# A change to a kernel

A Trainium2 kernel in raw Bass. Each change is traced through the code before it is run; then its result is given, and at the end why.

## The inputs

From the reference program:

~~~python
kernel_name = 'mk_xattn_ffn_d1_seqx_r4_129f37'
~~~

The reference program's inputs, by name, type and shape:

~~~text
x: float32 [4, 512, 512]
ctx_1024: float32 [4, 512, 256]
L0_xattn_Wq: float32 [128, 256]
L0_xattn_bq: float32 [128]
L0_xattn_Wk: float32 [128, 256]
L0_xattn_bk: float32 [128]
L0_ffn_gate_cp: float32 [8134]
L0_ffn_up_cp: float32 [8134]
L0_ffn_down_cp: float32 [8134]
~~~

## The kernel

This version passes the check below. Parts that the changes do not touch are left out, as marked.

~~~python
import numpy as np
import concourse.bass as bass
from concourse import mybir
from contextlib import ExitStack
BF16 = mybir.dt.np(mybir.dt.bfloat16)
B, TOK, HID, CTX, DK, INTER = 4, 512, 512, 256, 128, 2048
NCTRL = int(INTER * HID / 128.9)
STEP = (NCTRL - 1) / (INTER * HID - 1)
PERIOD = 1 / STEP
P = 128
NT = HID // P
CLS = 4
MT = INTER // P
G_NODES = 4 * CLS + 1
G_FN = 2 * G_NODES
G_K = 3 * G_FN
TAPS = 8
POWERS = 4
WROWS = TAPS * POWERS
# ... lines 20 to 25 left out
D_LIVE = 64
BLK = P // CLS
SHIFT = 7
STRIP = CLS * 2 * BLK
# ... lines 30 to 51 left out
def control(k):
    return np.clip(k, 0, NCTRL - 1)
def cell_residual(pos, left, right, knot):
    inside = (knot > left) & (knot < right)
    knot = np.where(inside, knot, right)
# ... lines 57 to 62 left out
def gate_layout():
    start = np.arange(INTER) * HID * STEP
    first = PERIOD * (1 - (start - np.floor(start)))
# ... lines 66 to 81 left out
    rows = np.stack([[np.flatnonzero((cls == a) & (down == w)) for w in range(CLS)] for a in range(CLS)])
    knot = np.rint(start + (offset + turn) * STEP).astype(np.int64)
    return nodes, cell, hidden, rows, knot, start
def blocks(w):
    return slice(w, w + 2) if w + 1 < CLS else slice(0, CLS, CLS - 1)
def constants():
    nodes, cell, hidden, rows, knot, start = gate_layout()
    c, at = {}, {}
    tiles = rows.transpose(1, 0, 2).reshape(MT, P)
    u = basis_at(hidden.astype(float), nodes)[0].reshape(CLS, P, G_FN)
    c["g_basis"] = np.tile(u.transpose(1, 0, 2)[:, :, None], (1, 1, 3, 1)).reshape(P, CLS * G_K).astype(np.float32)
# ... lines 93 to 99 stand in the diff
    pick = np.zeros((2, 2, 2, 32, CLS, 2, P))
    r2, r3 = np.zeros((P, INTER)), np.zeros((P, INTER))
    for a in range(CLS):
# ... lines 103 to 107 left out
        i = rows[a].ravel()
        place = ((knot[i] + (cell[h] // CLS)[:, None]) - start[i]) * PERIOD
# ... lines 110 to 163 left out
    return c, at, hidden, tiles
def xattn_spline_ffn_kernel(nc: bass.Bass, d, out: bass.AP):
# ... lines 166 to 168 left out
    with ctx:
        def sb(name, shape, dt, stack=ctx):
            return stack.enter_context(nc.sbuf_tensor(name, shape, dt))
        def sem(name):
            return ctx.enter_context(nc.semaphore(name))
# ... lines 174 to 180 stand in the diff
        eps = sb("eps", [P, NT], f32)
        ones = sb("ones", [P, 1, 1], f32)
        gu_r = [sb(f"{n}_r", [P, CLS, CLS * P], f32r) for n in ("gate", "up")]
        gu_v = [sb(f"{n}_v", [G_K, MT, P], f32r) for n in ("gate", "up")]
        d_v = sb("d_v", [P, 2, HID], f32r)
        d_u = sb("d_u", [P, MT, 2, P], f32r)
        ctxT = sb("ctxT", [P, CTX // P, TOK], f32)
        qk = sb("qk", [P, 2, TOK], f32)
        x = sb("x", [P, NT, HID], f32)
        xT = sb("xT", [P, NT, TOK], f32)
        xh = sb("xh", [P, NT, TOK], f32r)
        xl = sb("xl", [P, NT, TOK], f32r)
        prob = sb("prob", [P, NT, TOK], f32)
        ph = sb("ph", [P, NT, TOK], f32r)
        pl = sb("pl", [P, NT, TOK], f32r)
# ... lines 196 to 198 left out
        bst1, bst2 = sb("bst1", [P, NT, 6], f32), sb("bst2", [P, NT, 6], f32)
        mv1, mv2 = sb("mv1", [P, NT, 2], f32), sb("mv2", [P, NT, 2], f32)
# ... lines 201 to 211 stand in the diff
        win_h, win_hl = (sb(n, [P, INTER], bf16, prep) for n in ("win_h", "win_hl"))
# ... lines 213 to 219 stand in the diff
        again = ExitStack()
        sb("pad2", [P, MT * STRIP + 2 * CLS * G_K + 4 * HID + INTER], f32, again)
        rd3 = sb("rd3", [P, MT * STRIP], fp16, again)
        rd2 = sb("rd2", [P, MT * STRIP], fp16, again)
        again.close()
        d_r = sb("d_r", [P, MT, STRIP], f32r)
        ih = sb("ih", [P, MT, TOK], f32r)
        xres = sb("xres", [P, NT, HID], f32)
        inter = sb("inter", [P, 3, TOK], f32)
# ... lines 229 to 234 stand in the diff
            return row.rearrange("p (g r l) -> p g r l", g=CLS, r=CLS)[:, :, blocks(w)]
        def live(part, w):
            first, n = 2 * w, 16 if w + 1 < CLS else 15
            row = d_u[:, CLS * w:CLS * (w + 1), part]
            if w + 1 < CLS:
                return row.rearrange("p m (q e) -> p m q e", e=8)[:, :, :, first:first + 4]
            return row[:, :, first:first + 8 * n].rearrange("p m (q e) -> p m q e", e=8)[:, :, :, 0:4]
        def live_basis(w):
            n = 16 if w + 1 < CLS else 15
            return basis_f[:, CLS * w:CLS * (w + 1), 0:4 * n].rearrange("p m (q e) -> p m q e", e=4)
        def in_tiles(psum):
            return psum[0:G_K, :].rearrange("p (w n) -> p w n", w=CLS)
        bank = [ctx.enter_context(nc.psum_tensor(f"bank{n}", [P, 512], f32)) for n in range(8)]
        gbank, ubank, obank = bank[0:2], bank[2:4], bank[0:4]
        zgbank, zdbank = bank[4], bank[5]
        abank = bank[6:8]
        names = """wqk_in bqk_in ident_in basis_in ctx_in x_in xt_in win_in pick_in power_in coef_in r_in rd_in dnode_in dbasis_in
            knot_in out_stored
            consts_set du_zero win_hi win_split power_done node_mm node_hi node_done
            jump_sums jump_k2 jump_c jump_d jump_hi jump_split res_mm res_mul res_done
# ... lines 255 to 264 stand in the diff
            for t in range(2):
                st.softmax(0, t)
# ... lines 267 to 272 left out
                st.softmax(0, t)
            for r in range(2):
                st.spread(r)
            st.residual(0)
            st.scale(0)
            for u in range(2):
                st.node_weights(u)
            st.spread(2)
            st.residual(1)
            for t in range(2):
# ... lines 283 to 310 left out
            st.xm(0, 2)
# ... lines 312 to 315 left out
            st.xm(0, 3)
            st.jumps()
            for r in range(8, 10):
                st.spread(r)
# ... lines 320 to 325 stand in the diff
            st.spread(10)
            st.cast_t(0, 1)
# ... lines 328 to 342 left out
            st.spread(15)
            for r in range(14, 16):
# ... lines 345 to 389 stand in the diff
            st.gate_up(b, 14)
# ... lines 391 to 396 stand in the diff
                st.softmax(a, 0)
                st.energy(a, 0)
            st.down_basis(b, 13)
            if a is not None:
# ... lines 401 to 451 left out
        def program(eng, st):
            attention_only(st)
            with eng.Fori(0, B - 1) as b:
                ffn(st, b, b + 1)
            ffn(st, B - 1)
        block = ctx.enter_context(nc.Block())
        @block.sync
# ... lines 459 to 471 stand in the diff
            load(r3g[:], "g_r3", "r_in")
            load(power[:], "g_power", "power_in")
            load(coef[:].rearrange("p u a n -> p u (a n)"), "g_coef", "coef_in")
            load(g_low[:], "g_low", "coef_in")
            load(ident[:], "ident", "ident_in")
            sp.dma_start(xT[:], d["xT"][0]).then_inc(s["xt_in"], 16)
            sp.dma_start(x[:], d["x"][0]).then_inc(s["x_in"], 16)
# ... lines 479 to 487 stand in the diff
            def store(b, t):
                sp.wait_ge(s["out_added"], NT * b + t + 1)
                sp.dma_start(out[bass.ds(b, 1), t].rearrange("a p n -> (a p) n"), xres[:, t]).then_inc(s["out_stored"], 16)
            def fetch(src, b):
                return d[src][bass.ds(b, 1)].rearrange("a p t n -> (a p) t n")
            def batch(b, more):
                sp.wait_ge(s["xn2_done"], NT * (b + 1))
                sp.wait_ge(s["x1_kept"], b + 1)
                sp.dma_start(x[:], fetch("x", b + 1)).then_inc(s["x_in"], 16)
# ... lines 497 to 503 stand in the diff
            sp.wait_ge(s["qk_mm"], 2)
            sp.dma_start(ctxT[:], d["ctxT"][1]).then_inc(s["ctx_in"], 16)
            with sp.Fori(0, B - 2) as b:
                batch(b, True)
            batch(B - 2, False)
            for t in range(NT):
                store(B - 1, t)
            sp.wait_ge(s["out_stored"], 16 * NT * B + 1)
        @block.scalar
        def _(act):
            class Stages:
                def constants():
                    pass
                def split_windows(a):
                    c = slice(a * HID, (a + 1) * HID)
                    act.wait_ge(s["win_in"], 5 * 16)
                    nc.scalar.activation(win_h[:, c], win[:, c], ACT.Copy).then_inc(s["win_hi"], 1)
                def qk(b):
                    for n in range(2):
# ... lines 523 to 531 stand in the diff
                    pass
# ... lines 533 to 539 stand in the diff
                    pass
                def scale(b):
# ... lines 542 to 548 left out
                def split_prob(b, t):
                    act.wait_ge(s["pT_mm"], NT * b + t + 1)
                    nc.scalar.activation(ph[:, t], abank[t % 2][:], ACT.Copy).then_inc(s["ph_done"], 1)
                def split_x(b):
# ... lines 553 to 555 left out
                    nc.scalar.activation(xh[:], xT[:], ACT.Copy).then_inc(s["xh_done"], 1)
                def powers(a):
                    pass
                def node_weights(u):
                    n, a = u // CLS, u % CLS
                    act.wait_ge(s["node_mm"], u + 1)
                    nc.scalar.activation(gu_v[n][:, a:MT:CLS], in_tiles(bank[4 + u % 2]), ACT.Copy).then_inc(s["node_hi"], 1)
                def down_nodes():
                    act.wait_ge(s["dtap_sum"], 2)
                    nc.scalar.activation(d_v[:, 0], d_coef[:, 0], ACT.Copy).then_inc(s["dv_hi"], 1)
                def jump_inputs():
                    act.wait_ge(s["knot_in"], 32)
                    nc.scalar.activation(knots[:, 2], knots[:, 2], ACT.Copy, scale=0.75).then_inc(s["jump_k2"], 1)
                def jumps():
                    for k in range(2):
                        act.wait_ge(s["jump_d"], k + 1)
                        nc.scalar.activation(jump[k], (ja, jb)[k], ACT.Copy).then_inc(s["jump_hi"], 1)
                def down_factors():
                    act.wait_ge(s["dbasis_in"], 16)
                    act.wait_ge(s["du_zero"], 1)
                    for w in range(CLS):
                        nc.scalar.activation(live(0, w), live_basis(w), ACT.Copy).then_inc(s["du_hi"], 1)
                def xm(b, t):
                    pass
                def add_xm(b, t):
# ... lines 581 to 593 stand in the diff
                    act.wait_ge(s["zg_mm"], b + 1)
                    if isinstance(b, int) and b == 0 or not isinstance(b, int):
                        act.wait_ge(s["res_done"], RES)
                        act.wait_ge(s["du_done"], CLS)
                        act.wait_ge(s["dv_done"], 1)
                    nc.scalar.activation(zg[:], zgbank[0:G_K, :], ACT.Copy).then_inc(s["zg_hi"], 1)
                def gate_up(b, m):
                    pass
                def activate(b, m):
                    act.wait_ge(s["g_mm"], MT * b + m + 1)
# ... lines 604 to 619 stand in the diff
            V = nc.vector
            class Stages:
                def constants():
                    V.memset(eps[:], EPS)
                    V.memset(ones[:], 1.0).then_inc(s["out_stored"], 1)
                    V.memset(neghalf[:], -0.5).then_inc(s["consts_set"], 1)
                def split_windows(a):
                    c = slice(a * HID, (a + 1) * HID)
# ... lines 628 to 634 stand in the diff
                        last = V.bn_stats(bst1[:, t], x[:, t])
                    last.then_inc(s["stats1"], 1)
                    dve.wait_ge(s["consts_set"], 1)
                    dve.wait_ge(s["stats1"], b + 1)
                    for t in range(NT):
                        last = V.bn_aggr(mv1[:, t], bst1[:, t])
                    last.then_inc(s["mv1_done"], 1)
                def mean_shift(b):
                    dve.wait_ge(s["rstd1_done"], b + 1)
                    V.scalar_tensor_tensor(nmr1[:], mv1[:, :, 0], -1.0, rstd1[:], ALU.mult, ALU.mult).then_inc(s["nmr_done"], 1)
                def energy(b, t):
                    pass
                def softmax(b, t):
                    dve.wait_ge(s["energy_mm"], NT * b + t + 1)
                    V.tensor_reduce(nmax[:, t:t + 1], abank[t % 2][:], AX.X, ALU.max, negate=True).then_inc(s["max_done"], 1)
                def scale(b):
                    dve.wait_ge(s["exp_done"], NT * (b + 1))
                    V.reciprocal(rinv[:], rsum[:]).then_inc(s["rinv_done"], 1)
                    dve.wait_ge(s["rinv_done"], b + 1)
                    for t in range(NT):
                        V.tensor_scalar(prob[:, t], prob[:, t], rinv[:, t:t + 1], None, ALU.mult).then_inc(s["prob_done"], 1)
                def spread(r):
                    pass
                def residual(r):
# ... lines 659 to 666 left out
                    for k, part in enumerate((r2g, r3g) if r < 2 * CLS else (rd2, rd3)):
                        V.tensor_tensor(prod2[:, r % 2, k], bank[2 * (r % 2) + k][:], part[:, n * HID:(n + 1) * HID], ALU.mult).then_inc(s["res_mul"], 1)
                def prob_t(b, t):
# ... lines 670 to 678 stand in the diff
                def node_weights(u):
                    n, a = u // CLS, u % CLS
# ... lines 681 to 684 left out
                    V.scalar_tensor_tensor(part, part.bitcast(f32), g_low[:, 1:2], in_tiles(bank[4 + u % 2]), ALU.mult, ALU.add).then_inc(s["node_done"], 1)
                def down_nodes():
                    dve.wait_ge(s["dtap_mul"], 4)
                    V.tensor_tensor(d_coef[:, 0:2], d_coef[:, 0:2], d_coef[:, 2:4], ALU.add).then_inc(s["dtap_sum"], 1)
                    dve.wait_ge(s["dtap_sum"], 1)
                    V.tensor_tensor(d_coef[:, 0], d_coef[:, 0], d_coef[:, 1], ALU.add).then_inc(s["dtap_sum"], 1)
                    dve.wait_ge(s["dtap_sum"], 2)
                    dve.wait_ge(s["dv_hi"], 1)
                    V.tensor_tensor(d_v[:, 1], d_coef[:, 0], d_v[:, 0].bitcast(f32), ALU.subtract).then_inc(s["dv_done"], 1)
                def jump_inputs():
                    pass
                def jumps():
                    dve.wait_ge(s["jump_sums"], 4)
                    V.scalar_tensor_tensor(ja, jb, 2.0, ja, ALU.mult, ALU.add).then_inc(s["jump_d"], 1)
# ... lines 699 to 703 left out
                    for k in range(2):
                        dve.wait_ge(s["jump_hi"], k + 1)
                        V.tensor_tensor(jump[k][HALF:P], (ja, jb)[k][HALF:P], jump[k][HALF:P], ALU.subtract).then_inc(s["jump_split"], 1)
                def down_factors():
                    for w in range(CLS):
                        dve.wait_ge(s["du_hi"], w + 1)
                        V.tensor_tensor(live(1, w), live_basis(w), live(0, w).bitcast(f32), ALU.subtract).then_inc(s["du_done"], 1)
                def xm(b, t):
                    pass
                def add_xm(b, t):
                    dve.wait_ge(s["xm_scaled"], NT * b + t + 1)
                    V.tensor_tensor(x[:, t], x[:, t], xm_[:, t % 2], ALU.add).then_inc(s["x1_added"], 1)
                    dve.wait_ge(s["x1_added"], NT * b + t + 1)
                    V.bn_stats(bst2[:, t], x[:, t]).then_inc(s["stats2"], 1)
                    dve.wait_ge(s["consts_set"], 1)
                    dve.wait_ge(s["stats2"], NT * b + t + 1)
                    V.bn_aggr(mv2[:, t], bst2[:, t]).then_inc(s["mv2_done"], 1)
                    if t:
                        normalise(b, t - 1)
# ... lines 723 to 730 stand in the diff
                    dve.wait_ge(s["zg_hi"], b + 1)
                    V.scalar_tensor_tensor(zg[:], zg[:].bitcast(f32), g_low[:, 0:1], zgbank[0:G_K, :], ALU.mult, ALU.add).then_inc(s["zg_done"], 1)
                def gate_up(b, m):
                    pass
                def activate(b, m):
# ... lines 736 to 743 stand in the diff
                    dve.wait_ge(s["zd_hi"], b + 1)
                    V.tensor_tensor(zd[:, 1], zdbank[:], zd[:, 0].bitcast(f32), ALU.subtract).then_inc(s["zd_done"], 1)
                def down(b, t, tiles):
                    pass
                def down_tail(b, t):
                    dve.wait_ge(s["out_mm"], NT * b + t + 1)
                    dve.wait_ge(s["x1_kept"], b + 1)
                    V.tensor_tensor(xres[:, t], xres[:, t], obank[t][:], ALU.add).then_inc(s["out_added"], 1)
            def normalise(b, t):
                dve.wait_ge(s["rstd2_done"], NT * b + t + 1)
                V.tensor_scalar(xn2[:, t], x[:, t], mv2[:, t, 0:1], rstd2[:, t:t + 1], ALU.subtract, ALU.mult).then_inc(s["xn2_done"], 1)
            xm_ = xm
            program(dve, Stages)
        @block.gpsimd
        def _(pool):
            G = nc.gpsimd
            class Stages:
                def constants():
                    G.memset(d_u[:].bitcast(f32), 0.0).then_inc(s["du_zero"], 1)
                def split_windows(a):
# ... lines 764 to 769 stand in the diff
                    G.tensor_tensor(ve1[:], mv1[:, :, 1], eps[:], ALU.add).then_inc(s["ve1_done"], 1)
# ... lines 771 to 782 left out
                def residual(r):
                    pool.wait_ge(s["res_mul"], 2 * r + 2)
                    if r < 2 * CLS:
                        dst = gu_r[r // CLS][:, r % CLS]
# ... lines 787 to 792 stand in the diff
                    pass
# ... lines 794 to 797 left out
                def powers(a):
                    if a == 0:
                        pool.wait_ge(s["win_in"], 5 * 16)
                        pool.wait_ge(s["power_in"], 16)
                    c = slice(a * HID, (a + 1) * HID)
                    G.tensor_tensor(power[:, c], power[:, c], win[0:2 * WROWS, c], ALU.mult).then_inc(s["power_done"], 1)
# ... lines 804 to 822 left out
                def xm(b, t):
                    pass
                def add_xm(b, t):
                    pool.wait_ge(s["mv2_done"], NT * b + t + 1)
                    G.tensor_tensor(ve2[:, t:t + 1], mv2[:, t, 1:2], eps[:, t:t + 1], ALU.add).then_inc(s["ve2_done"], 1)
                    pool.wait_ge(s["ve2_done"], NT * b + t + 1)
                    G.tensor_tensor(rstd2[:, t:t + 1], ve2[:, t:t + 1], neghalf[:, t:t + 1], ALU.pow).then_inc(s["rstd2_done"], 1)
# ... lines 830 to 833 left out
                def project(b):
                    pool.wait_ge(s["res_done"], RES)
                    pool.wait_ge(s["du_done"], CLS)
                    pool.wait_ge(s["dv_done"], 1)
                    pool.wait_ge(s["x1_added"], NT * (b + 1))
                    pool.wait_ge(s["out_stored"], 16 * NT * b + 1)
                    G.tensor_tensor(xres[:], x[:], ones[:].broadcast_to([P, NT, HID]), ALU.mult).then_inc(s["x1_kept"], 1)
# ... lines 841 to 846 stand in the diff
                    G.tensor_tensor(il[:, m % 2], inter[:, m % 3], ih[:, m].bitcast(f32), ALU.subtract).then_inc(s["il_done"], 1)
# ... lines 848 to 857 left out
        def _(pe):
            mm = nc.tensor.matmul
            class Stages:
                def constants():
                    pe.wait_ge(s["wqk_in"], 2 * 16)
# ... lines 863 to 882 stand in the diff
                    pass
# ... lines 884 to 887 left out
                def spread(r):
# ... lines 889 to 896 left out
                    for k in range(2):
                        dst = bank[2 * (r % 2) + k]
                        if r < 2 * CLS:
                            c = slice(r % CLS * HID, (r % CLS + 1) * HID)
                            last = mm(dst[:], pick[:, r // CLS, r % CLS, k], win_hl[:, c], start=True, stop=True)
                        else:
                            for n in range(2):
                                m = 2 * (r - 2 * CLS) + n
                                last = mm(dst[:, n * STRIP:(n + 1) * STRIP], spread_[:, m], in_blocks(jump[k], m // CLS), start=True, stop=True)
                    last.then_inc(s["res_mm"], 1)
                def prob_t(b, t):
# ... lines 908 to 912 left out
                    for m in range(NT):
                        last = nc.tensor.transpose(abank[t % 2][:, m * P:(m + 1) * P], prob[:, m, t * P:(t + 1) * P], ident[:])
# ... lines 915 to 937 left out
                def xm(b, t):
# ... lines 939 to 944 left out
                    for n in range(NT):
                        mm(abank[t % 2][:], xh[:, n, c], ph[:, n], start=n == 0, stop=False)
                        mm(abank[t % 2][:], xh[:, n, c], pl[:, n], start=False, stop=False)
                        last = mm(abank[t % 2][:], xl[:, n, c], ph[:, n], start=False, stop=n == NT - 1)
                    last.then_inc(s["xm_mm"], 1)
                def add_xm(b, t):
                    pass
                def norm_t(b, t):
                    if t == 0:
# ... lines 954 to 971 stand in the diff
                    if m == 0:
                        pe.wait_ge(s["zg_done"], b + 1)
                        pe.wait_ge(s["xn2r_done"], NT * (b + 1))
                        pe.wait_ge(s["res_done"], RES)
                        pe.wait_ge(s["du_done"], CLS)
                        pe.wait_ge(s["dv_done"], 1)
                    for n, (dst, read) in enumerate(((gbank, "silu_done"), (ubank, "mult_done"))):
                        if m >= 2:
                            pe.wait_ge(s[read], MT * b + m - 1)
                        mm(dst[m % 2][:], gu_r[n][:, a, w * P:(w + 1) * P], xn2r[:, a], start=True, stop=False)
# ... lines 982 to 987 stand in the diff
                        pe.wait_ge(s["zd_done"], b)
                    pe.wait_ge(s["ih_done"], MT * b + m + 1)
                    mm(zdbank[:], d_u[:, m, 0], ih[:, m], start=m == 0, stop=False)
                    mm(zdbank[:], d_u[:, m, 1], ih[:, m], start=False, stop=False)
                    pe.wait_ge(s["il_done"], MT * b + m + 1)
                    mm(zdbank[:], d_u[:, m, 0], il[:, m % 2], start=False, stop=m == MT - 1).then_inc(s["zd_mm"], 1)
                def down_split(b):
                    pass
                def down(b, t, tiles):
                    if t == 0:
                        if tiles[0] == 0:
                            pe.wait_ge(s["silu_done"], MT * b + MT - 1)
                        pe.wait_ge(s["ih_done"], MT * b + tiles[-1] + 1)
                    if t == 1:
                        pe.wait_ge(s["mult_done"], MT * (b + 1))
                    for m in tiles:
                        mm(in_blocks(obank[t][:], m // CLS), ih[:, m, t * P:(t + 1) * P], d_r[:, m], start=m == 0, stop=False, skip_group_check=True)
                def down_tail(b, t):
                    if t == 0:
                        pe.wait_ge(s["zd_done"], b + 1)
                    for z, v in ((0, 0), (0, 1), (1, 0)):
                        last = mm(obank[t][:], zd[:, z, t * P:(t + 1) * P], d_v[:, v], start=False, stop=(z, v) == (1, 0), skip_group_check=True)
                    last.then_inc(s["out_mm"], 1)
            qk_, spread_ = qk, spread
            program(pe, Stages)
def kernel(x, ctx_1024, L0_xattn_Wq, L0_xattn_bq, L0_xattn_Wk, L0_xattn_bk, L0_ffn_gate_cp, L0_ffn_up_cp, L0_ffn_down_cp):
    import concourse.bacc as bacc
    from concourse.bass_utils import run_bass_kernel_spmd
    c, at, hidden, _ = constants()
    x, ctx_1024, wq, bq, wk, bk, gate, up, down = (np.asarray(a) for a in (
        x, ctx_1024, L0_xattn_Wq, L0_xattn_bq, L0_xattn_Wk, L0_xattn_bk, L0_ffn_gate_cp, L0_ffn_up_cp, L0_ffn_down_cp))
    x, context = x[:, :, hidden], ctx_1024[:, hidden]
    def tiled(a):
        return a.reshape(*a.shape[:-2], -1, P, a.shape[-1]).swapaxes(-3, -2)
# ... lines 1022 to 1027 stand in the diff
    nc = bacc.Bacc("TRN2", target_bir_lowering=False, num_devices=1)
    d = {k[3:]: nc.dram_tensor(k, v.shape, mybir.dt.from_np(v.dtype), kind="ExternalInput").ap() for k, v in arrays.items()}
    out = nc.dram_tensor("out", (B, NT, P, HID), mybir.dt.float32, kind="ExternalOutput").ap()
# ... lines 1031 to 1033 left out
    return np.ascontiguousarray(got.reshape(B, TOK, HID)[:, :, back])
~~~

## The check

Each version is built for the chip and then run in the instruction-level simulator with its race detector on. The run must end, and the outputs must be finite and agree with the reference within bounds. A version can fail by a data race, a semaphore race, a deadlock, NaN or inf, wrong values, a read of memory that it has not written, or a refusal by the build. The simulator fills memory that was never written with NaN and refuses most reads of bytes that still belong to an earlier tile.

## Change 1, to the kernel above

~~~diff
--- before.py
+++ after.py
@@ -93,7 +93,7 @@
     part = np.arange(G_K) // G_FN
     c["g_low"] = np.stack([-1.0 * (part == 1), -1.0 * (part == 2)], -1).astype(np.float32)
     byclass = rows.reshape(INTER)
-    at["g_win"] = np.tile(control(knot[byclass] + np.arange(-2, TAPS - 2)[:, None]), (POWERS, 1))
+    at["g_win"] = at["g_node"] = np.tile(control(knot[byclass] + np.arange(-2, TAPS - 2)[:, None]), (POWERS, 1))
     power = np.zeros((POWERS, TAPS, INTER))
     coef = np.zeros((2, 2, WROWS, CLS, G_K))
     jump = {2: np.array([0.5, -1, 0, 1, -0.5]), 3: np.array([0.5, -2, 3, -2, 0.5])}
@@ -174,7 +174,8 @@
         wqk = sb("wqk", [P, 2, CTX // P, DK], f32)
         bqk = sb("bqk", [DK, 2], f32)
         ident = sb("ident", [P, P], f32)
-        g_basis = sb("g_basis", [P, CLS, G_K], f32)
+        wqk_h, wqk_l = (sb(f"wqk_{n}", [P, 2, CTX // P, DK], f32r) for n in "hl")
+        g_basis_h, g_basis_l = (sb(f"g_basis_{n}", [P, CLS, G_K], f32r) for n in "hl")
         g_low = sb("g_low", [G_K, 2], f32)
         g_winlow = sb("g_winlow", [P, 1], f32)
         neghalf = sb("neghalf", [P, NT], f32)
@@ -201,11 +202,13 @@
         ve1, ve2 = sb("ve1", [P, NT], f32), sb("ve2", [P, NT], f32)
         rstd1, rstd2 = sb("rstd1", [P, NT], f32), sb("rstd2", [P, NT], f32)
         nmr1 = sb("nmr1", [P, NT], f32)
-        xn2, xn2T, xn2r, xm = xT, prob, xh, qk
+        xn2, xn2r, xn2l, xm = xT, xh, pl, qk
+        g_basis = qk[:].rearrange("p a n -> p (a n)")[:, 0:CLS * G_K].rearrange("p (a n) -> p a n", a=CLS)
+        ctx_h, ctx_l = xl[:, 0:2], xl[:, 2:4]
         prep = ExitStack()
         power = sb("power", [2 * WROWS, INTER], f32, prep)
         pick = sb("pick", [P, 2, CLS, 2, P], bf16, prep)
-        sb("pad", [P, MT * STRIP - INTER - CLS * 2 * P], f32, prep)
+        basis_f = sb("basis_f", [P, MT, D_LIVE], f32, prep)
         coef = sb("coef", [2 * WROWS, 2, CLS, G_K], f32, prep)
         prod2 = sb("prod2", [P, 2, 2, HID], f32, prep)
         win = sb("win", [P, INTER], f32, prep)
@@ -213,7 +216,6 @@
         r2g, r3g = (sb(n, [P, INTER], fp16, prep) for n in ("r2g", "r3g"))
         knots = sb("knots", [P, 5, HID], f32, prep)
         spread = sb("spread", [P, MT, P], bf16, prep)
-        basis_f = sb("basis_f", [P, MT, D_LIVE], f32, prep)
         d_coef = sb("d_coef", [P, 4, HID], f32, prep)
         d_pt = sb("d_pt", [P, 4, HID], f32, prep)
         prep.close()
@@ -229,6 +231,7 @@
         il = sb("il", [P, 2, TOK], f32r)
         zd = sb("zd", [P, 2, TOK], f32r)
         zg = sb("zg", [G_K, TOK], f32r)
+        qk_h, qk_l = sb("qk_h", [P, 2, TOK], f32r), zd
         ja, jb = (win[:, n * HID:(n + 1) * HID] for n in range(2))
         jump = [knots[:, 3 + n, 0:HID // 2].bitcast(bf16) for n in range(2)]
         def in_blocks(row, w):
@@ -255,10 +258,13 @@
             dtap_mul dtap_sum dv_hi dv_done du_hi du_done
             qk_mm qk_done energy_mm max_done exp_done rinv_done prob_done pT_mm ph_done pl_done
             stats1 mv1_done ve1_done rstd1_done nmr_done xh_done xsplit_done xm_mm xm_scaled x1_added
-            stats2 mv2_done ve2_done rstd2_done xn2_done xn2T_mm xn2t_copied xn2r_done
+            stats2 mv2_done ve2_done rstd2_done xn2_done xn2T_mm xn2r_done xn2l_done
+            wqk_hi wqk_split basis_hi basis_split ctx_hi ctx_split qkl_done
             x1_kept zg_mm zg_hi zg_done g_mm u_mm silu_done mult_done ih_done il_done zd_mm zd_hi zd_done
             out_mm out_added"""
         s = {n: sem(n) for n in names.split()}
+        def first(b):
+            return isinstance(b, int) and b == 0
         def attention_only(st):
             st.constants()
             st.qk(0)
@@ -320,6 +326,8 @@
             st.add_xm(0, 2)
             st.add_xm(0, 3)
             st.down_factors()
+            st.split_weights()
+            st.split_basis()
             st.cast_t(0, 0)
             st.norm_t(0, 0)
             st.residual(8)
@@ -345,45 +353,60 @@
                 st.residual(r)
         def ffn(st, b, a=None):
             st.project(b)
-            for m in range(2):
-                st.activate(b, m)
+            st.activate(b, 0)
+            st.activate(b, 1)
+            st.round_inter(b, 0)
             if a is not None:
+                st.split_ctx(a)
                 st.qk(a)
             st.gate_up(b, 0)
             st.activate(b, 2)
+            st.round_inter(b, 1)
             for m in range(1, 3):
                 st.gate_up(b, m)
             st.activate(b, 3)
+            st.round_inter(b, 2)
             st.gate_up(b, 3)
             st.activate(b, 4)
+            st.round_inter(b, 3)
             st.down_basis(b, 0)
             st.gate_up(b, 4)
             st.down_basis(b, 1)
             st.activate(b, 5)
+            st.round_inter(b, 4)
             st.gate_up(b, 5)
             st.activate(b, 6)
+            st.round_inter(b, 5)
             st.down_basis(b, 2)
             st.activate(b, 7)
+            st.round_inter(b, 6)
             st.gate_up(b, 6)
             st.down_basis(b, 3)
             st.gate_up(b, 7)
             st.down_basis(b, 4)
             st.gate_up(b, 8)
             st.down_basis(b, 5)
-            for m in range(8, 10):
-                st.activate(b, m)
+            st.activate(b, 8)
+            st.round_inter(b, 7)
+            st.activate(b, 9)
+            st.round_inter(b, 8)
             st.gate_up(b, 9)
             st.activate(b, 10)
+            st.round_inter(b, 9)
             st.down_basis(b, 6)
             st.gate_up(b, 10)
             st.down_basis(b, 7)
             st.gate_up(b, 11)
             st.down_basis(b, 8)
-            for m in range(11, 13):
-                st.activate(b, m)
+            st.activate(b, 11)
+            st.round_inter(b, 10)
+            st.activate(b, 12)
+            st.round_inter(b, 11)
             st.gate_up(b, 12)
-            for m in range(13, 15):
-                st.activate(b, m)
+            st.activate(b, 13)
+            st.round_inter(b, 12)
+            st.activate(b, 14)
+            st.round_inter(b, 13)
             st.down_basis(b, 9)
             st.gate_up(b, 13)
             st.down_basis(b, 10)
@@ -391,6 +414,8 @@
             st.down_basis(b, 11)
             st.gate_up(b, 15)
             st.activate(b, 15)
+            st.round_inter(b, 14)
+            st.round_inter(b, 15)
             st.down_basis(b, 12)
             if a is not None:
                 st.split_x(a)
@@ -459,13 +484,18 @@
         def _(sp):
             def load(dst, name, signal):
                 sp.dma_start(dst, d[name]).then_inc(s[signal], 16)
+            def load_window(n, name):
+                rows = d[name].rearrange("(r q) n -> r (q n)", q=P // WROWS)
+                sp.dma_start(win[WROWS * n:WROWS * (n + 1), :], rows).then_inc(s["win_in"], 16)
             load(wqk[:, 1], "wkT", "wqk_in")
             load(wqk[:, 0], "wqT", "wqk_in")
             sp.dma_start(ctxT[:], d["ctxT"][0]).then_inc(s["ctx_in"], 16)
             load(bqk[:, 0:1], "bq", "bqk_in")
             load(bqk[:, 1:2], "bk", "bqk_in")
-            for n, name in enumerate(("g_win", "u_win", "g_win", "u_win")):
-                load(win[32 * n:32 * n + 32, :], name, "win_in")
+            load_window(0, "g_node")
+            load_window(1, "u_node")
+            load(win[64:96, :], "g_win", "win_in")
+            load(win[96:128, :], "u_win", "win_in")
             load(g_winlow[:], "g_winlow", "win_in")
             load(pick[:].rearrange("p u a k n -> p u (a k n)"), "g_pick", "pick_in")
             load(r2g[:], "g_r2", "r_in")
@@ -479,9 +509,10 @@
             load(knots[:].rearrange("p w n -> p (w n)"), "d_knot", "knot_in")
             load(spread[:].rearrange("p m n -> p (m n)"), "d_spread", "knot_in")
             load(basis_f[:].rearrange("p m n -> p (m n)"), "d_basis", "dbasis_in")
-            load(g_basis[:].rearrange("p a n -> p (a n)"), "g_basis", "basis_in")
             load(d_coef[:].rearrange("p k n -> p (k n)"), "d_coef", "dnode_in")
             load(d_pt[:].rearrange("p k n -> p (k n)"), "d_node", "dnode_in")
+            sp.wait_ge(s["energy_mm"], NT)
+            load(g_basis.rearrange("p a n -> p (a n)"), "g_basis", "basis_in")
             sp.wait_ge(s["res_mul"], 4 * CLS)
             load(rd2[:], "d_r2", "rd_in")
             load(rd3[:], "d_r3", "rd_in")
@@ -497,7 +528,7 @@
                 sp.wait_ge(s["xn2T_mm"], NT * (b + 1))
                 sp.dma_start(xT[:], fetch("xT", b + 1)).then_inc(s["xt_in"], 16)
                 if more:
-                    sp.wait_ge(s["qk_mm"], 2 * b + 4)
+                    sp.wait_ge(s["ctx_split"], b + 1)
                     sp.dma_start(ctxT[:], fetch("ctxT", b + 2)).then_inc(s["ctx_in"], 16)
                 for t in range(NT):
                     store(b, t)
@@ -523,9 +554,19 @@
                         act.wait_ge(s["qk_mm"], 2 * b + n + 1)
                         if n == 0:
                             act.wait_ge(s["bqk_in"], 2 * 16)
-                            if not (isinstance(b, int) and b == 0):
-                                act.wait_ge(s["x1_added"], NT * b)
-                        nc.scalar.activation(qk_[:, n], abank[n][:], ACT.Identity, bias=bqk[:, n:n + 1]).then_inc(s["qk_done"], 1)
+                            act.wait_ge(s["energy_mm"], NT * b)
+                        dst = qk if first(b) else qk_h
+                        nc.scalar.activation(dst[:, n], abank[n][:], ACT.Identity, bias=bqk[:, n:n + 1]).then_inc(s["qk_done"], 1)
+                def split_ctx(b):
+                    act.wait_ge(s["ctx_in"], 16 * (b + 1))
+                    act.wait_ge(s["xm_mm"], NT * b)
+                    nc.scalar.activation(ctx_h, ctxT[:], ACT.Copy).then_inc(s["ctx_hi"], 1)
+                def split_weights():
+                    act.wait_ge(s["wqk_in"], 2 * 16)
+                    nc.scalar.activation(wqk_h[:], wqk[:], ACT.Copy).then_inc(s["wqk_hi"], 1)
+                def split_basis():
+                    act.wait_ge(s["basis_in"], 16)
+                    nc.scalar.activation(g_basis_h[:], g_basis, ACT.Copy).then_inc(s["basis_hi"], 1)
                 def stats(b):
                     pass
                 def energy(b, t):
@@ -533,7 +574,7 @@
                 def softmax(b, t):
                     act.wait_ge(s["max_done"], NT * b + t + 1)
                     if t == 0 and not (isinstance(b, int) and b == 0):
-                        act.wait_ge(s["zg_mm"], b)
+                        act.wait_ge(s["pT_mm"], NT * b)
                     nc.scalar.activation(prob[:, t], abank[t % 2][:], ACT.Exp, bias=nmax[:, t:t + 1],
                                          accum_out=rsum[:, t:t + 1]).then_inc(s["exp_done"], 1)
                 def mean_shift(b):
@@ -581,13 +622,14 @@
                     act.wait_ge(s["xm_mm"], NT * b + t + 1)
                     if t == 0:
                         act.wait_ge(s["nmr_done"], b + 1)
+                        act.wait_ge(s["basis_split"], 1)
                     if t >= 2:
                         act.wait_ge(s["x1_added"], NT * b + t - 1)
                     nc.scalar.activation(xm_[:, t % 2], abank[t % 2][:], ACT.Identity, bias=nmr1[:, t:t + 1],
                                          scale=rstd1[:, t:t + 1]).then_inc(s["xm_scaled"], 1)
                 def cast_t(b, t):
                     act.wait_ge(s["xn2T_mm"], NT * b + t + 1)
-                    nc.scalar.activation(xn2T[:, t], abank[t % 2][:], ACT.Copy).then_inc(s["xn2t_copied"], 1)
+                    nc.scalar.activation(xn2r[:, t], abank[t % 2][:], ACT.Copy).then_inc(s["xn2r_done"], 1)
                 def norm_t(b, t):
                     pass
                 def project(b):
@@ -604,16 +646,20 @@
                     if m >= 3:
                         act.wait_ge(s["il_done"], MT * b + m - 2)
                     nc.scalar.activation(inter[:, m % 3], gbank[m % 2][:], ACT.Silu).then_inc(s["silu_done"], 1)
+                def round_inter(b, m):
+                    act.wait_ge(s["mult_done"], MT * b + m + 1)
+                    nc.scalar.activation(ih[:, m], inter[:, m % 3], ACT.Copy).then_inc(s["ih_done"], 1)
                 def down_basis(b, m):
                     pass
                 def down_split(b):
                     act.wait_ge(s["zd_mm"], MT * (b + 1))
+                    act.wait_ge(s["energy_mm"], NT * (b + 1) if isinstance(b, int) and b == B - 1 else NT * (b + 2))
                     nc.scalar.activation(zd[:, 0], zdbank[:], ACT.Copy).then_inc(s["zd_hi"], 1)
                 def down(b, t, tiles):
                     pass
                 def down_tail(b, t):
                     pass
-            qk_, xm_ = qk, xm
+            xm_ = xm
             program(act, Stages)
         @block.vector
         def _(dve):
@@ -628,7 +674,22 @@
                     dve.wait_ge(s["win_hi"], a + 1)
                     V.scalar_tensor_tensor(win_hl[:, c], win_h[:, c], g_winlow[:], win[:, c], ALU.mult, ALU.add).then_inc(s["win_split"], 1)
                 def qk(b):
-                    pass
+                    if first(b):
+                        return
+                    dve.wait_ge(s["out_mm"], NT * (b - 1))
+                    for n in range(2):
+                        dve.wait_ge(s["bqk_in"], 2 * 16)
+                        dve.wait_ge(s["qk_done"], 2 * b + n + 1)
+                        V.scalar_tensor_tensor(qk_l[:, n], abank[n][:], bqk[:, n:n + 1], qk_h[:, n].bitcast(f32), ALU.add, ALU.subtract).then_inc(s["qkl_done"], 1)
+                def split_ctx(b):
+                    dve.wait_ge(s["ctx_hi"], b)
+                    V.tensor_tensor(ctx_l, ctxT[:], ctx_h.bitcast(f32), ALU.subtract).then_inc(s["ctx_split"], 1)
+                def split_weights():
+                    dve.wait_ge(s["wqk_hi"], 1)
+                    V.tensor_tensor(wqk_l[:], wqk[:], wqk_h[:].bitcast(f32), ALU.subtract).then_inc(s["wqk_split"], 1)
+                def split_basis():
+                    dve.wait_ge(s["basis_hi"], 1)
+                    V.tensor_tensor(g_basis_l[:], g_basis, g_basis_h[:].bitcast(f32), ALU.subtract).then_inc(s["basis_split"], 1)
                 def stats(b):
                     dve.wait_ge(s["x_in"], 16 * (b + 1))
                     for t in range(NT):
@@ -670,9 +731,12 @@
                     pass
                 def split_prob(b, t):
                     dve.wait_ge(s["ph_done"], NT * b + t + 1)
+                    if t == 0 and not first(b):
+                        dve.wait_ge(s["zg_mm"], b)
                     V.tensor_tensor(pl[:, t], abank[t % 2][:], ph[:, t].bitcast(f32), ALU.subtract).then_inc(s["pl_done"], 1)
                 def split_x(b):
                     dve.wait_ge(s["xh_done"], b + 1)
+                    dve.wait_ge(s["qk_mm"], 2 * b + 2)
                     V.tensor_tensor(xl[:], xT[:], xh[:].bitcast(f32), ALU.subtract).then_inc(s["xsplit_done"], 1)
                 def powers(a):
                     pass
@@ -723,8 +787,8 @@
                     if t == NT - 1:
                         normalise(b, t)
                 def cast_t(b, t):
-                    dve.wait_ge(s["xn2t_copied"], NT * b + t + 1)
-                    V.tensor_copy(xn2r[:, t], xn2T[:, t]).then_inc(s["xn2r_done"], 1)
+                    dve.wait_ge(s["xn2r_done"], NT * b + t + 1)
+                    V.tensor_tensor(xn2l[:, t], abank[t % 2][:], xn2r[:, t].bitcast(f32), ALU.subtract).then_inc(s["xn2l_done"], 1)
                 def norm_t(b, t):
                     pass
                 def project(b):
@@ -736,8 +800,8 @@
                     dve.wait_ge(s["silu_done"], MT * b + m + 1)
                     dve.wait_ge(s["u_mm"], MT * b + m + 1)
                     V.tensor_tensor(inter[:, m % 3], inter[:, m % 3], ubank[m % 2][:], ALU.mult).then_inc(s["mult_done"], 1)
-                    dve.wait_ge(s["mult_done"], MT * b + m + 1)
-                    V.tensor_copy(ih[:, m], inter[:, m % 3]).then_inc(s["ih_done"], 1)
+                def round_inter(b, m):
+                    pass
                 def down_basis(b, m):
                     pass
                 def down_split(b):
@@ -764,6 +828,12 @@
                     pass
                 def qk(b):
                     pass
+                def split_ctx(b):
+                    pass
+                def split_weights():
+                    pass
+                def split_basis():
+                    pass
                 def stats(b):
                     pool.wait_ge(s["consts_set"], 1)
                     pool.wait_ge(s["mv1_done"], b + 1)
@@ -787,6 +857,8 @@
                     else:
                         if r == 2 * CLS:
                             pool.wait_ge(s["node_mm"], 2 * CLS)
+                        if r == 2 * CLS + 6:
+                            pool.wait_ge(s["du_done"], CLS)
                         dst = d_r[:, 2 * (r - 2 * CLS):2 * (r - 2 * CLS) + 2].rearrange("p m n -> p (m n)")
                     G.tensor_tensor(dst, prod2[:, r % 2, 0], prod2[:, r % 2, 1], ALU.add).then_inc(s["res_done"], 1)
                 def prob_t(b, t):
@@ -841,6 +913,8 @@
                 def gate_up(b, m):
                     pass
                 def activate(b, m):
+                    pass
+                def round_inter(b, m):
                     pool.wait_ge(s["ih_done"], MT * b + m + 1)
                     if m >= 2:
                         pool.wait_ge(s["zd_mm"], MT * b + m - 1)
@@ -863,20 +937,46 @@
                 def split_windows(a):
                     pass
                 def qk(b):
-                    pe.wait_ge(s["ctx_in"], 16 * (b + 1))
-                    pe.wait_ge(s["xn2t_copied"], NT * b)
+                    if first(b):
+                        pe.wait_ge(s["ctx_in"], 16)
+                    else:
+                        pe.wait_ge(s["ctx_split"], b)
+                        pe.wait_ge(s["wqk_split"], 1)
+                        pe.wait_ge(s["xn2l_done"], NT * b)
                     for n in range(2):
                         for c in range(CTX // P):
-                            last = mm(abank[n][:], wqk[:, n, c], ctxT[:, c], start=c == 0, stop=c == CTX // P - 1)
+                            start, stop = c == 0, c == CTX // P - 1
+                            if first(b):
+                                last = mm(abank[n][:], wqk[:, n, c], ctxT[:, c], start=start, stop=stop)
+                            else:
+                                mm(abank[n][:], wqk_h[:, n, c], ctx_h[:, c], start=start, stop=False)
+                                mm(abank[n][:], wqk_l[:, n, c], ctx_h[:, c], start=False, stop=False)
+                                last = mm(abank[n][:], wqk_h[:, n, c], ctx_l[:, c], start=False, stop=stop)
                         last.then_inc(s["qk_mm"], 1)
+                def split_ctx(b):
+                    pass
+                def split_weights():
+                    pass
+                def split_basis():
+                    pass
                 def stats(b):
                     pass
                 def energy(b, t):
                     if t == 0:
-                        pe.wait_ge(s["qk_done"], 2 * b + 2)
+                        if first(b):
+                            pe.wait_ge(s["qk_done"], 2)
+                        else:
+                            pe.wait_ge(s["qkl_done"], 2 * b)
                     if t >= 2:
                         pe.wait_ge(s["exp_done"], NT * b + t - 1)
-                    mm(abank[t % 2][:], qk_[:, 0, t * P:(t + 1) * P], qk_[:, 1], start=True, stop=True).then_inc(s["energy_mm"], 1)
+                    c = slice(t * P, (t + 1) * P)
+                    if first(b):
+                        last = mm(abank[t % 2][:], qk_[:, 0, c], qk_[:, 1], start=True, stop=True)
+                    else:
+                        mm(abank[t % 2][:], qk_h[:, 0, c], qk_h[:, 1], start=True, stop=False)
+                        mm(abank[t % 2][:], qk_l[:, 0, c], qk_h[:, 1], start=False, stop=False)
+                        last = mm(abank[t % 2][:], qk_h[:, 0, c], qk_l[:, 1], start=False, stop=True)
+                    last.then_inc(s["energy_mm"], 1)
                 def softmax(b, t):
                     pass
                 def mean_shift(b):
@@ -954,18 +1054,21 @@
                         pe.wait_ge(s["xn2_done"], NT * (b + 1))
                         pe.wait_ge(s["xm_scaled"], NT * (b + 1))
                     if t >= 2:
-                        pe.wait_ge(s["xn2t_copied"], NT * b + t - 1)
+                        pe.wait_ge(s["xn2l_done"], NT * b + t - 1)
                     for l in range(NT):
                         last = nc.tensor.transpose(abank[t % 2][:, l * P:(l + 1) * P], xn2[:, l, t * P:(t + 1) * P], ident[:])
                     last.then_inc(s["xn2T_mm"], 1)
                 def cast_t(b, t):
                     pass
                 def project(b):
-                    pe.wait_ge(s["xn2t_copied"], NT * (b + 1))
+                    pe.wait_ge(s["xn2r_done"], NT * (b + 1))
                     pe.wait_ge(s["node_done"], 2 * CLS)
-                    pe.wait_ge(s["basis_in"], 16)
+                    pe.wait_ge(s["basis_split"], 1)
                     for a in range(CLS):
-                        last = mm(zgbank[0:G_K, :], g_basis[:, a], xn2T[:, a], start=a == 0, stop=a == CLS - 1)
+                        pe.wait_ge(s["xn2l_done"], NT * b + a + 1)
+                        mm(zgbank[0:G_K, :], g_basis_h[:, a], xn2r[:, a], start=a == 0, stop=False)
+                        mm(zgbank[0:G_K, :], g_basis_l[:, a], xn2r[:, a], start=False, stop=False)
+                        last = mm(zgbank[0:G_K, :], g_basis_h[:, a], xn2l[:, a], start=False, stop=a == CLS - 1)
                     last.then_inc(s["zg_mm"], 1)
                 def gate_up(b, m):
                     w, a = m // CLS, m % CLS
@@ -982,6 +1085,8 @@
                     for n, (dst, done) in enumerate(((gbank, "g_mm"), (ubank, "u_mm"))):
                         mm(dst[m % 2][:], gu_v[n][:, m], zg[:], start=False, stop=True).then_inc(s[done], 1)
                 def activate(b, m):
+                    pass
+                def round_inter(b, m):
                     pass
                 def down_basis(b, m):
                     if m == 0:
@@ -1022,6 +1127,7 @@
     arrays = dict(
         c, x=tiled(x), xT=tiled(x.swapaxes(1, 2)), ctxT=tiled(context.swapaxes(1, 2)),
         wqT=tiled(wq.T), wkT=tiled(wk.T), bq=bq.reshape(DK, 1), bk=bk.reshape(DK, 1),
+        g_node=gate[at["g_node"]].reshape(P, -1), u_node=up[at["g_node"]].reshape(P, -1),
         g_win=gate[at["g_win"]], u_win=up[at["g_win"]],
         d_node=down[at["d_node"]].reshape(P, -1), d_knot=down[at["d_knot"]].reshape(P, -1))
     arrays = {f"in_{k}": np.ascontiguousarray(v) for k, v in arrays.items()}
~~~

### Trace

1. Hunks in order.
 - `at["g_node"]` is added as a second name for the `g_win` index table, 32 x 2048.
 - `wqk_h/l`, `g_basis_h/l` are new f32r buffers. The own `g_basis` buffer goes.
 - `xn2r = xh`, `xn2l = pl`. `g_basis` becomes a view of `qk`, which `xm` also names. `ctx_h/l` are views of `xl`. `basis_f` takes the place of `pad`.
 - `qk_h` is new, and `qk_l` is `zd`. New semaphores include `basis_hi`, `basis_split`, `ctx_split` and `qkl_done`.
 - Schedule: `split_weights` and `split_basis` come after `add_xm(0, 3)`; `round_inter` and `split_ctx` go into `ffn`.
 - Sync: `load_window` is added, and the `g_basis` load is held on `energy_mm`.
 - Scalar: `qk`, splits, `softmax`, `add_xm`, `cast_t`, `round_inter` and `down_split` change.
 - Vector: low halves are formed, and rounding of `ih` leaves. Pool: a wait at r = 14, and `il` moves to `round_inter`. Tensor: three-product forms for batches after 0 and for `project`. Host: `g_node`, `u_node`.

2. Window load. `gate[at["g_node"]]` has 32 * 2048 = 65536 elements, reshaped to (128, 512). With q = 128 // 32 = 4, the view `"(r q) n -> r (q n)"` is 32 rows of 2048, in the same C order. Four window loads plus `g_winlow` still make 5 * 16 on `win_in`.

3. Layout of the reused area, in f32 words. G_NODES = 17, so G_K = 102. The old pad is 4096 - 2048 - 1024 = 1024 words, and `basis_f` is 16 * 64 = 1024 words, so the first four buffers still end at 4096 and `pad2` (9008 words) still puts `rd3` on `win_h`. `basis_f` now lies at 3072..4095, under `d_r` rows of r = 14 and 15. Does Pool overwrite it while it is read? `if r == 2 * CLS + 6: pool.wait_ge(s["du_done"], CLS)` covers it: the Vector subtraction follows `du_hi`, hence the Scalar read too.

4. Space in bytes. Persistent tensors: the weights, constants and small ones up to `ones` come to 9976; `gu_r` and `gu_v` 32768; `d_v` 4096; `d_u` 16384; `ctxT` and `qk` 8192; seven 8192-byte tensors 57344; statistics 336. That is 129096. The reused area peaks at 20784 words = 83136. The sum is 212232 against about 208 KiB. Lines 196 to 198 are left out, so the total cannot be finished; small columns there would fit, and nothing printed shows a refusal.

5. `qk_h` spans words 18432..19455, over old `d_coef` and `d_pt`. Is the first write ordered after their readers? Scalar runs `project(b)` first, with `act.wait_ge(s["dv_done"], 1)`, and `dv_done` comes after the last `d_coef` use. That orders it.

6. `qk_l = zd`. For a = 1 the Vector wait is `out_mm >= 0`; for a = 2 it is 4, so batch 0's `down_tail` has finished reading `zd`. The reverse direction is `energy_mm >= NT * (b + 2)` in `down_split`: 8 at b = 0, all energies of batch 1. Where the later `softmax(a, t)` stand against `down_split` is in left-out lines, so no deadlock or safety claim is made beyond this.

7. `g_basis` in `qk`. Batch 0 writes `qk` on Scalar, and four energy matmuls read it. The load follows `sp.wait_ge(s["energy_mm"], NT)`, so the DMA cannot overwrite live queries. The other end is `xm`, the same bytes, written by Scalar in `add_xm`. What keeps that write from destroying the basis before it is split? The new line `act.wait_ge(s["basis_split"], 1)` at t == 0.

8. Who raises `basis_split`? Only Vector's `split_basis`, after `dve.wait_ge(s["basis_hi"], 1)`. `basis_hi` is raised only by Scalar's `split_basis`. The diff adds one call, `st.split_basis()`, in `attention_only`, after `st.add_xm(0, 2)`, `st.add_xm(0, 3)`, `st.down_factors()` and `st.split_weights()`. Each compute engine runs `program` in that order.

9. Could `add_xm(0, 0)`, whose call is in left-out lines, stand after `split_basis`? Test by counts. Scalar's `add_xm(0, 2)` needs `x1_added >= NT * b + t - 1` = 1. Vector raises `x1_added` in `add_xm(0, t)` only after `xm_scaled >= t + 1`. With (0, 0) missing before it, Vector's earliest candidate is (0, 1), needing `xm_scaled` = 2, while Scalar has at most one scaling done before stopping at (0, 2). That would have hung the passing kernel. So `add_xm(0, 0)` precedes `add_xm(0, 2)`, hence precedes `split_basis`, on Scalar as well.

10. Run it. Scalar reaches `add_xm(0, 0)`: `xm_mm` = 1 and `nmr_done` = 1 are met, then `basis_split >= 1` with the value 0. Scalar's own `split_basis` is later in the same stream, so `basis_hi` stays 0. Vector stops at `xm_scaled >= 1`, before its `split_basis`. The sequencer takes a stream's waits in order, so nothing further on Scalar can start. The Tensor queue then lacks `xm_scaled` = 1 for `xm(0, 2)`. No other increment of `basis_split` exists, and the arrival of the DMA (`basis_in` = 16) does not help.

11. Remaining places. `round_inter(b, m)` on Scalar waits `mult_done` for m, after `activate(b, m + 1)`; `inter` has three slots and `activate` m >= 3 still waits `il_done` for m - 3, whose rounding was issued earlier in the list. `cast_t` on Vector takes one PSUM input and one SBUF input, which is legal. `project` waits `xn2l_done` per a, up to NT * b + 4. None of these is reached before the stop in step 10.

12. Weighing: the cyclic wait in steps 8 to 10 holds on every schedule and lies in batch 0's attention, before any output. Space (step 4) is the only earlier risk, and the count points to a fit. The forecast is that Scalar and Vector will wait on each other for ever at `add_xm(0, 0)`.

Verdict before the run: it deadlocks (chance of passing: 3 in 100).

### Result

The version deadlocked.

~~~text
DeadlockException: Deadlock detected!
simulate(): machine quiescent with 46 timeline(s) still parked — deadlock:
  core 0 I-1078: parked on SemWait { wait: SyncWait { sync_type: semaphore, id: 161, ant_name: Some("mv2_done"), wait_mode: sem_ge_imm, wait_value: Some(1), wait_reg: None }, receive_overhead_ns: 35 }
  core 0 I-1408: parked on SemWait { wait: SyncWait { sync_type: semaphore, id: 158, ant_name: Some("xm_scaled"), wait_mode: sem_ge_imm, wait_value: Some(1), wait_reg: None }, receive_overhead_ns: 29 }
[cut]
~~~

## Trying a fix

Steps 8 to 10 found it: Pool lacks `mv2_done` 1, another stream `xm_scaled` 1; Scalar's `basis_split` wait is likely in the cut part. Split before `add_xm(0, 0)`. Likewise `qk(a)` on Tensor needs `ctx_split`, while Scalar's `activate(b, 0)` needs the later `gate_up(b, 0)`: `split_ctx` must precede it.

~~~diff
--- before.py
+++ after.py
@@ -282,4 +282,5 @@
             st.residual(0)
             st.scale(0)
+            st.split_basis()
             for u in range(2):
                 st.node_weights(u)
@@ -328,5 +329,4 @@
             st.down_factors()
             st.split_weights()
-            st.split_basis()
             st.cast_t(0, 0)
             st.norm_t(0, 0)
@@ -354,9 +354,10 @@
         def ffn(st, b, a=None):
             st.project(b)
+            if a is not None:
+                st.split_ctx(a)
             st.activate(b, 0)
             st.activate(b, 1)
             st.round_inter(b, 0)
             if a is not None:
-                st.split_ctx(a)
                 st.qk(a)
             st.gate_up(b, 0)
~~~

After `scale(0)` all four energies are independent of the split, so `basis_in` arrives and `basis_split` rises before `xm` is written. After `project(b)`, `split_ctx(a)` needs only `ctx_in` and `xm_mm`, both already on their way, so Tensor reaches `gate_up(b, 0)`. No buffer or count changes. The remaining risk is `down_split`, whose wait for `energy_mm` of the next batch meets softmax and energy calls in left-out lines. Chance of passing: 77 in 100.

The patched version passed the check.

The pass confirms that with both moves no wait is left that cannot be met; neither move was run alone, so the second cycle rests on the code, and the patched version was not run on a chip. The patch cures both circular waits and keeps every wait of the change. Scalar now meets the wait for `basis_in` earlier in its list, and `split_ctx` now precedes `activate(b, 0)`. The placing after `scale(0)` and the worry about `down_split` lean on left-out calls; the run shows no hang there.

## Why change 1 failed

The deciding rule, from the code: an engine takes its stream in order, so it cannot pass a wait whose increment depends on its own later instruction. Before the change `g_basis` had its own buffer and `add_xm` no such wait, while `qk(a)` waited only for `ctx_in` and `xn2t_copied`, neither of which needs `gate_up(b, 0)`.

On a chip. It would hang too (not run): the Trainium skill's "Debugging Trainium Hangs" lists unsatisfiable semaphore waits as a cause.

The trace in hindsight. The forecast before the first run was right; steps 8 to 10 decided it. One count in step 3 is false: the first three buffers (`power`, `pick`, `basis_f`: 2048 + 1024 + 1024 words) end at 4096, not the first four, since `coef` is the fourth; the conclusions of that step stand. Step 9 inferred the place of a left-out call; the parked `xm_scaled` >= 1 agrees with it. Step 4 left space open; the run reached simulation, so the build placed everything. Step 6 left the order around `down_split` open; the patched version passed with those lines unchanged. Step 11 passed over `split_ctx`, so the second cycle, `ctx_split` against `g_mm`, was missed.

To carry over. When a change adds a wait to guard a reused buffer, or splits an operand on another engine, list each engine's calls in order and check that the increment does not depend on a call standing later on the waiting engine; after one cycle, check the other new semaphores too.
